# A change to a kernel

A Trainium2 kernel in Tile for eight cores. Each change is traced through the code before it is run; then its result is given, and at the end why.

## The inputs

From the reference program:

~~~python
kernel_name = 'mk_conv_attn_hybrid_d2_conv_nhwc96_b0d37e'
~~~

The reference program's inputs, by name, type and shape, before any split over the cores:

~~~text
x: bfloat16 [4, 64, 64, 96]
L0_conv_ln_gamma: bfloat16 [96]
L0_conv_ln_beta: bfloat16 [96]
L0_conv_W_in: bfloat16 [96, 4896]
L0_conv_b_in: bfloat16 [4896]
L0_conv_W_out: bfloat16 [96, 96]
L0_conv_b_out: bfloat16 [96]
L1_attn_Wqkv: bfloat16 [96, 288]
L1_attn_bqkv: bfloat16 [288]
L1_attn_Wff: bfloat16 [96, 96]
L1_attn_bff: bfloat16 [96]
L1_ffn_W1: bfloat16 [384, 96]
L1_ffn_b1: bfloat16 [384]
L1_ffn_W2: bfloat16 [96, 384]
L1_ffn_b2: bfloat16 [96]
~~~

## The kernel

This version passes the check below. Lines that stand in the diff are not repeated here, as marked.

~~~python
import numpy as np
import ml_dtypes
import concourse.bass as bass
from concourse import mybir
from concourse.libnrt import get_dma_mask_from_physical, logical_to_physical_core_id
from concourse.libnrt import PhysicalAddress
BF = mybir.dt.bfloat16
F32 = mybir.dt.float32
F16 = mybir.dt.float16
U16 = mybir.dt.uint16
AL = mybir.AluOpType
AF = mybir.ActivationFunctionType
ET = mybir.EngineType
C = 96
H = 48
T = 4096
CH = 512
NCH = T // CH
NG = 4
GRP = 512
MAGIC = float(3 * 2 ** 30)
def input_shard_spec():
    return {"x": (("core_a", "core_b"), None, None, None)}
def _tables():
    bf = np.zeros((128, 128 + 144 + 96 + 96 + 64 + 96 + 64 * 12), np.float32)
    off = {}
    pos = 0
    def put(name, arr):
        nonlocal pos
        off[name] = (pos, arr.shape[0], arr.shape[1])
        bf[: arr.shape[0], pos:pos + arr.shape[1]] = arr
        pos += arr.shape[1]
    put("ident", np.eye(128, dtype=np.float32))
    ind = np.zeros((128, 144), np.float32)
    for cg in range(3):
        for p in range(128):
            ind[p, cg * 48 + cg * 16 + p // 8] = 1.0
    put("ind", ind)
    j = -1.0 / 96.0
    jhi = float(np.float32(j).astype(ml_dtypes.bfloat16))
    put("jhi", np.full((96, 96), jhi, np.float32))
    put("jlo", np.full((96, 96), j - jhi, np.float32))
    oh = np.zeros((96, 64), np.float32)
    for k in range(8):
        oh[:, k * 8 + k] = 1.0
    put("oh", oh)
    hm = np.zeros((96, 96), np.float32)
    for h in range(6):
        hm[h * 16:(h + 1) * 16, h * 16:(h + 1) * 16] = 0.25
    put("hm", hm)
    sel = np.zeros((8, 8 * 96), np.float32)
    for k in range(8):
        sel[k, k * 96:(k + 1) * 96] = 1.0
    put("sel", sel)
    f = np.zeros((96, 288), np.float32)
    f[:, 0:96] = np.eye(96) - 1.0 / 96.0
    for c in range(96):
        g = c // 3
        f[g * 3:(g + 1) * 3, 96 + c] = 1.0 / (3.0 * T)
    f[:, 192:288] = np.eye(96)
    return bf.astype(ml_dtypes.bfloat16), off, f
def kernel(tc, ins, outs):
    nc = tc.nc
    out = outs[0]
    x = ins["x"]
    tab, off, ftab = _tables()
    tab_d = nc.inline_tensor(tab, name="tab_bf")
    ftab_d = nc.inline_tensor(ftab, name="tab_f32")
    W_in, b_in = ins["L0_conv_W_in"], ins["L0_conv_b_in"]
# ... lines 70 to 101 stand in the diff
    for i, eng in enumerate((nc.sync, nc.scalar, nc.sync, nc.scalar)):
        eng.dma_start(out=xt[:, 2 * i:2 * i + 2], in_=xv[:, 2 * i:2 * i + 2])
    tabs = cp.tile([128, tab.shape[1]], BF, name="tabs")
    nc.gpsimd.dma_start(out=tabs[:], in_=tab_d[:, :])
    ftabs = cp.tile([C, 288], F32, name="ftabs")
    nc.gpsimd.dma_start(out=ftabs[:], in_=ftab_d[:, :])
    def K(name):
        o, r, n = off[name]
        return tabs[0:r, o:o + n]
    ident = K("ident")
# ... lines 112 to 126 stand in the diff
    betab = cp.tile([C, 1], BF, name="betab")
    nc.scalar.dma_start(out=betab[:], in_=ins["L0_conv_ln_beta"].rearrange("(n o) -> n o", o=1))
    Wo = cp.tile([H, 2, C], BF, name="Wo")
    nc.sync.dma_start(out=Wo[:, 0, :], in_=ins["L0_conv_W_out"][bass.ds(hb_sp * H, H), :])
# ... lines 131 to 209 stand in the diff
            nc.tensor.matmul(zp[:], W1[:], xT[:, m * CH:(m + 1) * CH], start=True, stop=True)
            nc.vector.tensor_copy(z[:, m * CH:(m + 1) * CH], zp[:])
            sq = wp.tile([C, CH], BF, name="sq")
            nc.scalar.activation(sq[:], zp[:], AF.Square)
# ... lines 214 to 309 stand in the diff
            nc.sync.dma_start(out=ubc[:, cg, :],
                              in_=du[H + cg * 16:H + (cg + 1) * 16, c0 + 1:c0 + 1 + CH].rearrange("(a o) t -> a o t", o=1).to_broadcast([16, 8, CH]))
        yp = ytile([H, CH], "yp")
        for cg in range(3):
            def proj(base, name):
                p = big(name)
# ... lines 316 to 329 stand in the diff
            for sh in range(2):
                init = 0.0 if m == 0 else prev[cg][:, sh, CH - 1:CH]
                nc.vector.tensor_tensor_scan(g[:, sh, :], ap_[:, sh, :], bp_[:, sh, :], init, AL.mult, AL.add)
            prev[cg] = g
            cgp = wp.tile([128, 2, CH], BF, name="cgp")
            eng = nc.gpsimd if (m * 3 + cg) % 2 == 0 else nc.vector
            eng.tensor_tensor(cgp[:], c_s[:], g[:], AL.mult)
            for sh in range(2):
                nc.tensor.matmul(yp[:], ind[:, cg, :], cgp[:, sh, :],
                                 start=(cg == 0 and sh == 0), stop=(cg == 2 and sh == 1))
# ... lines 340 to 408 stand in the diff
        y1 = wp.tile([128, 4, C], F16, name="y1")
# ... lines 410 to 421 stand in the diff
            if r == 0:
                cnt = 0
                for s in range(1, 8):
                    ps = logical_to_physical_core_id(arm.logical + s, arm.node_id_4)
                    cnt += bin(get_dma_mask_from_physical(ps, arm.pa.phys)).count("1")
                cc.wait_inc(sem, cnt, acquire=[gath[:]])
                for s in range(8):
                    src = fin[:] if s == 0 else gath[:, s, grp, :]
                    for kk in range(2):
                        nc.gpsimd.dma_start(out=ov[s // 2, 2 * grp + kk, s % 2],
                                            in_=src[kk * 64:(kk + 1) * 64, :])
            else:
                pa, mask = peer(arm, 0)
                cc.remote_dma(gath[:, r, grp, :], fin[:], remote_sem=sem,
                              pid=pa.pnc, routing_id=pa.rid, dma_engine_mask=mask)
~~~

## The check

Each version is built for the chip and then run in the instruction-level simulator with its race detector on. The run must end, and the outputs must be finite and agree with the reference within bounds. A version can fail by a data race, a semaphore race, a deadlock, NaN or inf, wrong values, a read of memory that it has not written, or a refusal by the build. The simulator fills memory that was never written with NaN and refuses most reads of bytes that still belong to an earlier tile. Tile gives a tile its slot at its first write; tiles of one tag take their slots in the order in which the code first writes them, while other ready work may be reordered; a deadlock over slots is found when the kernel is built. The race detector takes semaphore waits and drains, with what follows from them, as order. Queue order serves between TensorE's matmuls and transposes, except in the row-tile case below; on another engine it does not order a compute instruction's write after an earlier compute instruction's read, whatever the distance. It also counts as data races, when nothing orders them, two engines on one PSUM bank and 32-partition quadrant, reads included; two matmuls from different row tiles of one tiling mode into one bank and quadrant; and two Pool instructions in which different Q7 cores both read or both write the same 16 partitions, the cores being counted from each operand's start partition. A wait on an engine's compute instruction covers its earlier compute instructions. Most reads of SBUF or PSUM bytes last written under another tensor's name are refused, padding included.

## Change 1, to the kernel above

~~~diff
--- before.py
+++ after.py
@@ -70,32 +70,24 @@
     with (
         tc.sbuf_pool(name="const", bufs=1) as cp,
         tc.sbuf_pool(name="work", bufs=2) as wp,
-        tc.psum_pool(name="psb", bufs=2) as psb,
-        tc.psum_pool(name="psm", bufs=1) as psm,
     ):
-        def big(name):
-            return psb.tile([128, 2, 512], F32, name=name, tag="big")
-        def misc(shape, dt, name):
-            return psm.tile(shape, dt, name=name, tag="misc", bufs=2)
-        def ytile(shape, name):
-            return psm.tile(shape, F32, name=name, tag="y", bufs=1)
         yo = cp.tile([H, NG * GRP], BF, name="yo")
         s1o = cp.tile([C, C], BF, name="s1o")
         gath = cp.tile([128, 8, NG, 384], BF, name="gath")
         with tc.collective(
             replica_groups=[list(range(8))],
             shared_outs=[yo[:], s1o[:], gath[:]],
-            sems=9,
+            sems=6 + NG,
         ) as cc:
             body(nc, tc, cc, ins, out, x, tab, off, tab_d, ftab_d, W_in, b_in,
-                 cp, wp, psb, psm, big, misc, ytile, yo, s1o, gath)
+                 cp, wp, yo, s1o, gath)
 def peer(arm, rank):
     logical = arm.logical - arm.logical % 8 + rank
     phys = logical_to_physical_core_id(logical, arm.node_id_4)
     pa = PhysicalAddress.from_phys(phys, node_id=arm.node_id_4)
     return pa, get_dma_mask_from_physical(arm.pa.phys, phys)
 def body(nc, tc, cc, ins, out, x, tab, off, tab_d, ftab_d, W_in, b_in,
-         cp, wp, psb, psm, big, misc, ytile, yo, s1o, gath):
+         cp, wp, yo, s1o, gath):
     nc.scalar.preload_act_table_set("natural_log_exp_and_others")
     xt = cp.tile([128, 8, 4, C], BF, name="xt")
     xv = x.rearrange("b h w c -> (b h w) c").rearrange("(m p j) c -> p m j c", p=128, j=4)
@@ -112,15 +104,19 @@
     i96 = ident[0:C, 0:C]
     hb_sp = nc.sync.partition_id() % 2
     hb_pe = nc.tensor.partition_id() % 2
-    NW = 2 * H + H + 3 * 768
+    NW = 3 * H + 3 * 768
     W = cp.tile([C + 1, NW], BF, name="W")
     b_in2 = b_in.rearrange("(o n) -> o n", o=1)
-    spans = [(2 * C, H, 0, 48), (0, H, H, 48), (C, H, 2 * H, 48),
-             (3 * C, 768, 3 * H, 768), (3 * C + 1536, 768, 3 * H + 768, 768),
-             (3 * C + 3072, 768, 3 * H + 1536, 768)]
-    for base, n, dst, step in spans:
-        nc.sync.dma_start(out=W[0:C, dst:dst + n], in_=W_in[:, bass.ds(hb_sp * step + base, n)])
-        nc.sync.dma_start(out=W[C:C + 1, dst:dst + n], in_=b_in2[:, bass.ds(hb_sp * step + base, n)])
+    big_in = W_in[:, 3 * C:].rearrange("c (k n) -> c k n", k=3)
+    big_b = b_in2[:, 3 * C:].rearrange("c (k n) -> c k n", k=3)
+    for base, dst in ((2 * C, 0), (0, H)):
+        nc.sync.dma_start(out=W[0:C, dst:dst + H], in_=W_in[:, bass.ds(hb_sp * H + base, H)])
+        nc.sync.dma_start(out=W[C:C + 1, dst:dst + H], in_=b_in2[:, bass.ds(hb_sp * H + base, H)])
+    Wv = W[:, 3 * H:].rearrange("c (k n) -> c k n", k=3)
+    nc.sync.dma_start(out=Wv[0:C], in_=big_in[:, :, bass.ds(hb_sp * 768, 768)])
+    nc.sync.dma_start(out=Wv[C:C + 1], in_=big_b[:, :, bass.ds(hb_sp * 768, 768)])
+    nc.sync.dma_start(out=W[0:C, 2 * H:3 * H], in_=W_in[:, bass.ds(hb_sp * H + C, H)])
+    nc.sync.dma_start(out=W[C:C + 1, 2 * H:3 * H], in_=b_in2[:, bass.ds(hb_sp * H + C, H)])
     AO, BO, CO = 3 * H, 3 * H + 768, 3 * H + 1536
     gam8 = cp.tile([8, C], BF, name="gam8")
     nc.scalar.dma_start(out=gam8[:], in_=ins["L0_conv_ln_gamma"].rearrange("(o n) -> o n", o=1).to_broadcast([8, C]))
@@ -131,79 +127,119 @@
     nc.sync.dma_start(out=Wo[:, 1, :], in_=ins["L0_conv_W_out"][bass.ds(H - hb_sp * H, H), :])
     Ib = cp.tile([C + 1, C], BF, name="Ib")
     nc.vector.tensor_copy(Ib[0:C, :], i96)
-    nc.scalar.dma_start(out=Ib[C:C + 1, :], in_=ins["L0_conv_b_out"].rearrange("(o n) -> o n", o=1))
+    nc.gpsimd.dma_start(out=Ib[C:C + 1, :], in_=ins["L0_conv_b_out"].rearrange("(o n) -> o n", o=1))
     Wqkv = cp.tile([C + 1, 288], BF, name="Wqkv")
-    nc.scalar.dma_start(out=Wqkv[0:C, :], in_=ins["L1_attn_Wqkv"][:, :])
-    nc.scalar.dma_start(out=Wqkv[C:C + 1, :], in_=ins["L1_attn_bqkv"].rearrange("(o n) -> o n", o=1))
+    nc.gpsimd.dma_start(out=Wqkv[0:C, :], in_=ins["L1_attn_Wqkv"][:, :])
+    nc.gpsimd.dma_start(out=Wqkv[C:C + 1, :], in_=ins["L1_attn_bqkv"].rearrange("(o n) -> o n", o=1))
     Wff = cp.tile([C, C], BF, name="Wff")
-    nc.scalar.dma_start(out=Wff[:], in_=ins["L1_attn_Wff"][:, :])
+    nc.gpsimd.dma_start(out=Wff[:], in_=ins["L1_attn_Wff"][:, :])
     bff = cp.tile([1, C], BF, name="bff")
-    nc.scalar.dma_start(out=bff[:], in_=ins["L1_attn_bff"].rearrange("(o n) -> o n", o=1))
+    nc.gpsimd.dma_start(out=bff[:], in_=ins["L1_attn_bff"].rearrange("(o n) -> o n", o=1))
     w1 = cp.tile([128, 3, C], BF, name="w1")
-    nc.scalar.dma_start(out=w1[:], in_=ins["L1_ffn_W1"].rearrange("(b p) c -> p b c", p=128))
+    nc.gpsimd.dma_start(out=w1[:], in_=ins["L1_ffn_W1"].rearrange("(b p) c -> p b c", p=128))
     w2 = cp.tile([C, 384], BF, name="w2")
-    nc.scalar.dma_start(out=w2[:], in_=ins["L1_ffn_W2"][:, :])
+    nc.gpsimd.dma_start(out=w2[:], in_=ins["L1_ffn_W2"][:, :])
     b1 = cp.tile([128, 3, 1], BF, name="b1")
-    nc.scalar.dma_start(out=b1[:], in_=ins["L1_ffn_b1"].rearrange("(b p o) -> p b o", p=128, o=1))
+    nc.gpsimd.dma_start(out=b1[:], in_=ins["L1_ffn_b1"].rearrange("(b p o) -> p b o", p=128, o=1))
     b2 = cp.tile([128, C], BF, name="b2")
-    nc.scalar.dma_start(out=b2[:], in_=ins["L1_ffn_b2"].rearrange("(o n) -> o n", o=1).to_broadcast([128, C]))
-    eps = cp.tile([128, 3], F32, name="eps")
+    nc.gpsimd.dma_start(out=b2[:], in_=ins["L1_ffn_b2"].rearrange("(o n) -> o n", o=1).to_broadcast([128, C]))
+    eps = cp.tile([128, 2], F32, name="eps")
     nc.vector.memset(eps[:, 0:1], 1e-5)
     nc.vector.memset(eps[:, 1:2], 1e-3)
-    nc.vector.memset(eps[:, 2:3], 0.0)
     ones = cp.tile([128, 128], BF, name="ones")
     nc.vector.memset(ones[:], 1.0)
+    onef = cp.tile([1, C], F32, name="onef")
+    nc.vector.memset(onef[:], 1.0)
     xT = cp.tile([C + 1, T], BF, name="xT")
-    xn = cp.tile([C + 1, T], BF, name="xn")
+    xn = cp.tile([C + 1, T], F16, name="xn")
     ua = cp.tile([C + 1, NG * GRP], BF, name="ua")
     nc.gpsimd.memset(xT[C:C + 1, :], 1.0)
     nc.gpsimd.memset(xn[C:C + 1, :], 1.0)
     nc.gpsimd.memset(ua[C:C + 1, :], 1.0)
+    du = cp.tile([C, T + 1], F16, name="du")
+    nc.vector.memset(du[:, 0:1], 0.0)
+    gd = cp.tile([H, T], F16, name="gd")
+    ysb = cp.tile([H, 2, NG * GRP], BF, name="ysb")
+    tsb = cp.tile([C, NG * GRP], BF, name="tsb")
+    M = cp.tile([C + 1, C], BF, name="M")
+    W1T = cp.tile([C, 3, 128], F16, name="W1T")
+    W2T = cp.tile([128, 3, C], F16, name="W2T")
+    b1f = cp.tile([128, 3], F32, name="b1f")
+    b2h = cp.tile([128, C], F16, name="b2h")
+    WqT = cp.tile([C, C + 1], BF, name="WqT")
+    s1 = cp.tile([C, C], BF, name="s1")
+    n1 = cp.tile([C, C], BF, name="n1")
+    e97 = cp.tile([1, C + 1], BF, name="e97")
+    nc.vector.memset(e97[:], 0.0)
+    nc.vector.memset(e97[:, C:C + 1], 1.0)
     def q_mul(ap16):
         u = ap16.bitcast(U16)
         nc.vector.tensor_scalar(u, u, MAGIC, MAGIC, AL.add, AL.subtract)
-    G = misc([C, C], F32, "G")
-    S = ytile([C, 1], "S")
+    def norm(src, dst, n, alloc, evac):
+        zc = alloc([C, n], "zc")
+        nc.tensor.matmul(zc[:], i96, src, start=True, stop=False)
+        nc.tensor.matmul(zc[:], K("jhi"), src, start=False, stop=False)
+        nc.tensor.matmul(zc[:], K("jlo"), src, start=False, stop=True)
+        sq = wp.tile([C, n], BF, name="sq2")
+        nc.scalar.activation(sq[:], zc[:], AF.Square)
+        zs = wp.tile([C, n], BF, name="zs")
+        evac(zs[:], zc[:])
+        vs = alloc([1, n], "vv")
+        nc.tensor.matmul(vs[:], ones[0:C, 0:1], sq[:], start=True, stop=True)
+        lv = wp.tile([1, n], F32, name="lv2")
+        nc.scalar.activation(lv[:], vs[:], AF.Ln, bias=eps[0:1, 0:1], scale=1.0 / 96.0)
+        rf = wp.tile([1, n], F32, name="rf2")
+        nc.scalar.activation(rf[:], lv[:], AF.Exp, scale=-0.5)
+        rb = alloc([C, n], "rb")
+        nc.tensor.matmul(rb[:], onef[:], rf[:], start=True, stop=True)
+        nc.vector.tensor_tensor(dst, zs[:], rb[:], AL.mult)
+    with (
+        tc.psum_pool(name="psb", bufs=2) as psb,
+        tc.psum_pool(name="psm", bufs=1) as psm,
+    ):
+        scan_phase(**{k: v for k, v in locals().items()})
+    with tc.psum_pool(name="pst", bufs=1) as pst:
+        tail_phase(**{k: v for k, v in locals().items() if k not in ("psb", "psm")})
+def scan_phase(nc, tc, cc, ins, cp, wp, psb, psm, yo, s1o, xt, K, ident, i96, hb_pe, W, AO, BO, CO,
+               gam8, betab, Wo, Ib, Wqkv, Wff, bff, w1, w2, b1, b2, eps, ones, xT, xn, ua, du, gd, ysb, tsb,
+               M, W1T, W2T, b1f, b2h, WqT, s1, n1, e97, q_mul, norm, ftabs, **_):
+    def big(name):
+        return psb.tile([128, 2, CH], F32, name=name, tag="big")
+    def misc(shape, dt, name):
+        return psm.tile(shape, dt, name=name, tag="misc", bufs=2)
+    def ytile(shape, name):
+        return psm.tile(shape, F32, name=name, tag="y", bufs=1)
+    bst = cp.tile([C, 8, 6], F32, name="bst")
     for m in range(8):
+        tp = psb.tile([C, 4, 128], BF, name="tp", tag="big") if m % 2 else misc([C, 4, 128], BF, "tp")
         for j in range(4):
-            t = xt[:, m, j, :]
-            nc.tensor.matmul(G[:], t, t, start=(m + j == 0), stop=(m == 7 and j == 3))
-            nc.tensor.matmul(S[:], t, ones[:, 0:1], start=(m + j == 0), stop=(m == 7 and j == 3))
+            nc.tensor.transpose(tp[:, j, :], xt[:, m, j, :], ident)
+        nc.vector.bn_stats(bst[:, m, :], tp[:].rearrange("c j p -> c (j p)"))
+        nc.scalar.copy(xT[0:C, m * CH:(m + 1) * CH].rearrange("c (p j) -> c j p", j=4), tp[:])
     st = cp.tile([C, 8], F32, name="st")
-    gd_ = cp.tile([C, C], F32, name="gdiag")
-    nc.vector.scalar_tensor_tensor(gd_[:], G[:], 1.0, ftabs[:, 192:288], AL.mult, AL.mult, accum_out=st[:, 0:1])
-    nc.vector.tensor_copy(st[:, 1:2], S[:])
+    nc.vector.bn_aggr(st[:, 0:2], bst[:].rearrange("c a b -> c (a b)"))
+    nc.vector.scalar_tensor_tensor(st[:, 1:2], st[:, 0:1], st[:, 0:1], st[:, 1:2], AL.mult, AL.add)
     gs = misc([C, 2], F32, "gs")
     nc.tensor.matmul(gs[:], ftabs[:, 96:192], st[:, 0:2], start=True, stop=True)
     nc.vector.tensor_copy(st[:, 2:4], gs[:])
-    nc.vector.tensor_tensor(st[:, 4:5], st[:, 3:4], st[:, 3:4], AL.mult)
-    nc.vector.tensor_tensor(st[:, 4:5], st[:, 2:3], st[:, 4:5], AL.subtract)
-    nc.scalar.activation(st[:, 5:6], st[:, 4:5], AF.Ln, bias=eps[0:C, 0:1])
+    nc.vector.scalar_tensor_tensor(st[:, 4:5], st[:, 2:3], st[:, 2:3], st[:, 3:4], AL.mult, AL.subtract)
+    nc.scalar.activation(st[:, 5:6], st[:, 4:5], AF.Ln, bias=eps[0:C, 0:1], scale=-1.0)
     nc.scalar.activation(st[:, 6:7], st[:, 5:6], AF.Exp, scale=-0.5)
-    nc.vector.scalar_tensor_tensor(st[:, 7:8], st[:, 3:4], -1.0, st[:, 6:7], AL.mult, AL.mult)
-    W1 = cp.tile([C + 1, C], BF, name="Wcen")
+    W1 = cp.tile([C + 1, C], F16, name="Wcen")
     nc.vector.tensor_scalar(W1[0:C, :], ftabs[:, 0:96], st[:, 6:7], None, AL.mult)
+    nc.vector.scalar_tensor_tensor(st[:, 7:8], st[:, 2:3], -1.0, st[:, 6:7], AL.mult, AL.mult)
     po = misc([1, C], F32, "po")
     nc.tensor.matmul(po[:], st[:, 7:8], ftabs[:, 0:96], start=True, stop=True)
     nc.vector.tensor_copy(W1[C:C + 1, :], po[:])
-    for m in range(8):
-        tp = misc([C, 4, 128], BF, "tp")
-        for j in range(4):
-            nc.tensor.transpose(tp[:, j, :], xt[:, m, j, :], ident)
-        dst = xT[0:C, m * CH:(m + 1) * CH].rearrange("c (p j) -> c j p", j=4)
-        if m % 2 == 0:
-            nc.vector.tensor_copy(dst, tp[:])
-        else:
-            nc.scalar.copy(dst, tp[:])
-    selg = cp.tile([8, 8, C], BF, name="selg")
+    selg = cp.tile([8, 8, C], F16, name="selg")
     nc.vector.tensor_tensor(selg[:], K("sel").rearrange("p (a b) -> p a b", a=8),
                             gam8[:, None, :].to_broadcast([8, 8, C]), AL.mult)
     betaf = cp.tile([C, 1], F32, name="betaf")
     nc.vector.tensor_copy(betaf[:], betab[:])
-    z = cp.tile([C, T], BF, name="z")
+    z = cp.tile([C, T], F16, name="z")
     oh = K("oh").rearrange("p (a b) -> p a b", a=8)
-    for grp in ((0, 2), (2, 8)):
-        lo, hi = grp
+    last_exp = [None]
+    def layer_norm(lo, hi):
         vs = ytile([8, CH], "vs")
         for m in range(lo, hi):
             zp = misc([C, CH], F32, "zp")
@@ -214,96 +250,63 @@
             nc.tensor.matmul(vs[:], oh[:, m, :], sq[:], start=(m == lo), stop=(m == hi - 1))
         lv = wp.tile([8, CH], F32, name="lv", bufs=1)
         nc.scalar.activation(lv[:], vs[:], AF.Ln, bias=eps[0:8, 1:2], scale=1.0 / 96.0)
-        rf = wp.tile([8, CH], F32, name="rf", bufs=1)
-        nc.scalar.activation(rf[:], lv[:], AF.Exp, scale=-0.5)
-        rh = wp.tile([8, 2, CH], BF, name="rh", bufs=1)
-        nc.vector.tensor_copy(rh[:, 0, :], rf[:])
-        nc.vector.tensor_tensor(rh[:, 1, :], rf[:], rh[:, 0, :], AL.subtract)
+        rf = wp.tile([8, CH], F16, name="rf", bufs=1)
+        last_exp[0] = nc.scalar.activation(rf[:], lv[:], AF.Exp, scale=-0.5)
         for m in range(lo, hi):
             rb = misc([C, CH], F32, "rb")
-            nc.tensor.matmul(rb[:], selg[:, m, :], rh[:, 0, :], start=True, stop=False)
-            nc.tensor.matmul(rb[:], selg[:, m, :], rh[:, 1, :], start=False, stop=True)
+            nc.tensor.matmul(rb[:], selg[:, m, :], rf[:], start=True, stop=True)
             sl = slice(m * CH, (m + 1) * CH)
             nc.vector.tensor_tensor(xn[0:C, sl], z[:, sl], rb[:], AL.mult)
             nc.vector.tensor_scalar(xn[0:C, sl], xn[0:C, sl], betaf[:], None, AL.add)
-    du = cp.tile([C, T + 1], BF, name="du")
-    nc.vector.memset(du[:, 0:1], 0.0)
-    gd = cp.tile([H, T], BF, name="gd")
-    for m in range(8):
-        sl = slice(m * CH, (m + 1) * CH)
-        dup = misc([C, CH], F32, "dup")
-        nc.tensor.matmul(dup[:], W[:, 0:C], xn[:, sl], start=True, stop=True)
-        nc.scalar.copy(du[:, m * CH + 1:(m + 1) * CH + 1], dup[:])
-    for m in range(8):
-        sl = slice(m * CH, (m + 1) * CH)
-        gp = misc([H, CH], F32, "gp")
-        nc.tensor.matmul(gp[:], W[:, C:C + H], xn[:, sl], start=True, stop=True)
-        gsb = wp.tile([H, CH], BF, name="gsb")
-        nc.scalar.activation(gsb[:], gp[:], AF.Sigmoid)
-        nc.gpsimd.tensor_tensor(gd[:, sl], gsb[:], du[0:H, m * CH + 1:(m + 1) * CH + 1], AL.mult)
-    w1h = cp.tile([128, 3, C], F16, name="w1h")
-    nc.vector.tensor_copy(w1h[:], w1[:])
-    q_mul(w1h[:])
-    w1b = cp.tile([128, 3, C], BF, name="w1b")
-    nc.vector.tensor_copy(w1b[:], w1h[:])
-    W1T = cp.tile([C, 3, 128], F16, name="W1T")
-    w2h = cp.tile([C, 384], F16, name="w2h")
-    nc.vector.tensor_copy(w2h[:], w2[:])
-    q_mul(w2h[:])
-    w2b = cp.tile([C, 384], BF, name="w2b")
-    nc.vector.tensor_copy(w2b[:], w2h[:])
-    W2T = cp.tile([128, 3, C], F16, name="W2T")
-    for b in range(3):
-        tp = misc([C, 128], BF, "tw1")
-        nc.tensor.transpose(tp[:], w1b[:, b, :], ident)
-        nc.vector.tensor_copy(W1T[:, b, :], tp[:])
-        tp2 = misc([128, C], BF, "tw2")
-        nc.tensor.transpose(tp2[:], w2b[:, b * 128:(b + 1) * 128], i96)
-        nc.vector.tensor_copy(W2T[:, b, :], tp2[:])
-    b1h = cp.tile([128, 3], F16, name="b1h")
-    nc.vector.tensor_copy(b1h[:], b1[:, :, 0])
-    q_mul(b1h[:])
-    b1f = cp.tile([128, 3], F32, name="b1f")
-    nc.vector.tensor_copy(b1f[:], b1h[:])
-    b2h = cp.tile([128, C], F16, name="b2h")
-    nc.vector.tensor_copy(b2h[:], b2[:])
-    q_mul(b2h[:])
-    WqT = cp.tile([C, C + 1], BF, name="WqT")
-    tq = misc([C, C + 1], BF, "tq")
-    nc.tensor.transpose(tq[:], Wqkv[:, 0:C], ident[0:C + 1, 0:C + 1])
-    nc.vector.tensor_copy(WqT[:], tq[:])
-    ysb = cp.tile([H, 2, NG * GRP], BF, name="ysb")
-    tsb = cp.tile([C, NG * GRP], BF, name="tsb")
+            dup = misc([C, CH], F32, "dup")
+            nc.tensor.matmul(dup[:], W[:, 0:C], xn[:, sl], start=True, stop=True)
+            nc.scalar.copy(du[:, m * CH + 1:(m + 1) * CH + 1], dup[:])
+    def gates():
+        for m in range(8):
+            sl = slice(m * CH, (m + 1) * CH)
+            gp = misc([H, CH], F32, "gp")
+            nc.tensor.matmul(gp[:], W[:, C:C + H], xn[:, sl], start=True, stop=True)
+            gsb = wp.tile([H, CH], F16, name="gsb")
+            sg = nc.scalar.activation(gsb[:], gp[:], AF.Sigmoid)
+            tc.add_manual_dep(sg.ins, last_exp[0].ins.name,
+                              mybir.DependencyInfo(mybir.DependencyClass.NoSync, mybir.DependencyReason.DATA),
+                              reason="one activation table switch")
+            nc.vector.tensor_tensor(gd[:, sl], gsb[:], du[0:H, m * CH + 1:(m + 1) * CH + 1], AL.mult)
+    def post_weights():
+        w1h = cp.tile([128, 3, C], F16, name="w1h")
+        nc.vector.tensor_copy(w1h[:], w1[:])
+        q_mul(w1h[:])
+        w1b = cp.tile([128, 3, C], BF, name="w1b")
+        nc.vector.tensor_copy(w1b[:], w1h[:])
+        w2h = cp.tile([C, 384], F16, name="w2h")
+        nc.vector.tensor_copy(w2h[:], w2[:])
+        q_mul(w2h[:])
+        w2b = cp.tile([C, 384], BF, name="w2b")
+        nc.vector.tensor_copy(w2b[:], w2h[:])
+        for b in range(3):
+            tp = misc([C, 128], BF, "tw1")
+            nc.tensor.transpose(tp[:], w1b[:, b, :], ident)
+            nc.vector.tensor_copy(W1T[:, b, :], tp[:])
+            tp2 = misc([128, C], BF, "tw2")
+            nc.tensor.transpose(tp2[:], w2b[:, b * 128:(b + 1) * 128], i96)
+            nc.vector.tensor_copy(W2T[:, b, :], tp2[:])
+        b1h = cp.tile([128, 3], F16, name="b1h")
+        nc.vector.tensor_copy(b1h[:], b1[:, :, 0])
+        q_mul(b1h[:])
+        nc.vector.tensor_copy(b1f[:], b1h[:])
+        nc.vector.tensor_copy(b2h[:], b2[:])
+        q_mul(b2h[:])
+        tq = misc([C, C + 1], BF, "tq")
+        nc.tensor.transpose(tq[:], Wqkv[:, 0:C], ident[0:C + 1, 0:C + 1])
+        nc.vector.tensor_copy(WqT[:], tq[:])
     kvp = psm.tile([C, C], F32, name="kvp", tag="kv", bufs=1)
     ind = K("ind").rearrange("p (a b) -> p a b", a=3)
     prev = [None, None, None]
     xTv = xT[:].rearrange("c (k h w) -> c k h w", h=2, w=256)
-    def norm(src, dst, name):
-        zc = misc([C, GRP], F32, "zc" + name)
-        nc.tensor.matmul(zc[:], i96, src, start=True, stop=False)
-        nc.tensor.matmul(zc[:], K("jhi"), src, start=False, stop=False)
-        nc.tensor.matmul(zc[:], K("jlo"), src, start=False, stop=True)
-        sq = wp.tile([C, GRP], BF, name="sq2")
-        nc.scalar.activation(sq[:], zc[:], AF.Square)
-        zs = wp.tile([C, GRP], BF, name="zs")
-        nc.vector.tensor_copy(zs[:], zc[:])
-        vs = misc([1, GRP], F32, "vv" + name)
-        nc.tensor.matmul(vs[:], ones[0:C, 0:1], sq[:], start=True, stop=True)
-        lv = wp.tile([1, GRP], F32, name="lv2")
-        nc.scalar.activation(lv[:], vs[:], AF.Ln, bias=eps[0:1, 0:1], scale=1.0 / 96.0)
-        rf = wp.tile([1, GRP], F32, name="rf2")
-        nc.scalar.activation(rf[:], lv[:], AF.Exp, scale=-0.5)
-        rh = wp.tile([1, 2, GRP], BF, name="rh2")
-        nc.vector.tensor_copy(rh[:, 0, :], rf[:])
-        nc.vector.tensor_tensor(rh[:, 1, :], rf[:], rh[:, 0, :], AL.subtract)
-        rb = misc([C, GRP], F32, "rb" + name)
-        nc.tensor.matmul(rb[:], ones[0:1, 0:C], rh[:, 0, :], start=True, stop=False)
-        nc.tensor.matmul(rb[:], ones[0:1, 0:C], rh[:, 1, :], start=False, stop=True)
-        nc.vector.tensor_tensor(dst, zs[:], rb[:], AL.mult)
-    for m in range(NCH):
+    def chunk(m):
         c0 = m * CH
-        dbc = wp.tile([128, 3, CH], BF, name="dbc")
-        ubc = wp.tile([128, 3, CH], BF, name="ubc")
+        dbc = wp.tile([128, 3, CH], F16, name="dbc")
+        ubc = wp.tile([128, 3, CH], F16, name="ubc")
         for cg in range(3):
             nc.sync.dma_start(out=dbc[:, cg, :],
                               in_=du[cg * 16:(cg + 1) * 16, c0:c0 + CH].rearrange("(a o) t -> a o t", o=1).to_broadcast([16, 8, CH]))
@@ -316,14 +319,14 @@
                 for sh in range(2):
                     o = base + cg * 256 + sh
                     nc.tensor.matmul(p[:, sh, :], W[:, o:o + 255:2], xn[:, c0:c0 + CH], start=True, stop=True)
-                sb = wp.tile([128, 2, CH], BF, name=name + "s")
+                sb = wp.tile([128, 2, CH], F16, name=name + "s")
                 nc.scalar.copy(sb[:], p[:])
                 return sb
             a_s = proj(AO, "pa")
             b_s = proj(BO, "pb")
-            ap_ = wp.tile([128, 2, CH], BF, name="ap_")
+            ap_ = wp.tile([128, 2, CH], F16, name="ap_")
             nc.vector.tensor_tensor(ap_[:], a_s[:], dbc[:, cg:cg + 1, :].to_broadcast([128, 2, CH]), AL.mult)
-            bp_ = wp.tile([128, 2, CH], BF, name="bp_")
+            bp_ = wp.tile([128, 2, CH], F16, name="bp_")
             nc.gpsimd.tensor_tensor(bp_[:], b_s[:], ubc[:, cg:cg + 1, :].to_broadcast([128, 2, CH]), AL.mult)
             c_s = proj(CO, "pc")
             g = wp.tile([128, 2, CH], BF, name="g%d" % cg)
@@ -340,69 +343,87 @@
         nc.vector.tensor_tensor(ysb[:, :, m * 256:(m + 1) * 256],
                                 yp[:].rearrange("c (h w) -> c h w", h=2),
                                 gd[:, c0:c0 + CH].rearrange("c (h w) -> c h w", h=2), AL.mult)
-        if m % 2 == 1:
-            grp = m // 2
-            gs_ = slice(grp * GRP, (grp + 1) * GRP)
-            for arm in tc.SwitchCoreId([ET.Pool], n=128):
-                r = arm.logical % 8
-                pa, mask = peer(arm, r ^ 1)
-                cc.remote_dma(yo[:, gs_], ysb[:, 1 - r % 2, gs_], remote_sem=cc.sems[grp],
-                              pid=pa.pnc, routing_id=pa.rid, dma_engine_mask=mask)
-            cc.wait_inc(cc.sems[grp], 16, acquire=[yo[:, gs_]])
-            tp = misc([C, GRP], F32, "tps")
-            nc.tensor.matmul(tp[:], Ib[:], xTv[:, 2 * grp:2 * grp + 2, bass.ds(hb_pe, 1), :], start=True, stop=False)
-            nc.tensor.matmul(tp[:], Wo[:, 0, :], ysb[:, bass.ds(hb_pe, 1), gs_], start=False, stop=False)
-            nc.tensor.matmul(tp[:], Wo[:, 1, :], yo[:, gs_], start=False, stop=True)
-            nc.scalar.copy(tsb[:, gs_], tp[:])
-            norm(tsb[:, gs_], ua[0:C, gs_], "a")
-            kvt = big("kvt")
-            for s in range(4):
-                nc.tensor.matmul(kvt[:, s // 2, (s % 2) * 192:(s % 2) * 192 + 192],
-                                 ua[:, grp * GRP + s * 128:grp * GRP + (s + 1) * 128], Wqkv[:, C:3 * C], start=True, stop=True)
-            kvs = wp.tile([128, 2, 384], BF, name="kvs")
-            nc.scalar.copy(kvs[:], kvt[:, :, 0:384])
-            for s in range(4):
-                kk = kvs[:, s // 2, (s % 2) * 192:(s % 2) * 192 + 96]
-                vv = kvs[:, s // 2, (s % 2) * 192 + 96:(s % 2) * 192 + 192]
-                nc.tensor.matmul(kvp[:], vv, kk, start=(grp == 0 and s == 0), stop=(grp == 3 and s == 3))
-    s1 = cp.tile([C, C], BF, name="s1")
+    def send(idx, k0, k1):
+        cs = slice(k0 * 256, k1 * 256)
+        for arm in tc.SwitchCoreId([ET.Pool], n=128):
+            r = arm.logical % 8
+            pa, mask = peer(arm, r ^ 1)
+            cc.remote_dma(yo[:, cs], ysb[:, 1 - r % 2, cs], remote_sem=cc.sems[idx],
+                          pid=pa.pnc, routing_id=pa.rid, dma_engine_mask=mask)
+        cc.wait_inc(cc.sems[idx], 16, acquire=[yo[:, cs]])
+    def post(k0, k1):
+        n = (k1 - k0) * 256
+        cs = slice(k0 * 256, k1 * 256)
+        tp = misc([C, n], F32, "tps")
+        nc.tensor.matmul(tp[:], Ib[:], xTv[:, k0:k1, bass.ds(hb_pe, 1), :], start=True, stop=False)
+        nc.tensor.matmul(tp[:], Wo[:, 0, :], ysb[:, bass.ds(hb_pe, 1), cs], start=False, stop=False)
+        nc.tensor.matmul(tp[:], Wo[:, 1, :], yo[:, cs], start=False, stop=True)
+        nc.scalar.copy(tsb[:, cs], tp[:])
+        norm(tsb[:, cs], ua[0:C, cs], n, lambda sh, nm: misc(sh, F32, nm), nc.vector.tensor_copy)
+        kvt = big("kvt")
+        nt = n // 128
+        for s in range(nt):
+            nc.tensor.matmul(kvt[:, s // 2, (s % 2) * 192:(s % 2) * 192 + 192],
+                             ua[:, k0 * 256 + s * 128:k0 * 256 + (s + 1) * 128], Wqkv[:, C:3 * C], start=True, stop=True)
+        kvs = wp.tile([128, 2, 384], BF, name="kvs")
+        nc.scalar.copy(kvs[:, 0:nt // 2, :], kvt[:, 0:nt // 2, 0:384])
+        for s in range(nt):
+            kk = kvs[:, s // 2, (s % 2) * 192:(s % 2) * 192 + 96]
+            vv = kvs[:, s // 2, (s % 2) * 192 + 96:(s % 2) * 192 + 192]
+            nc.tensor.matmul(kvp[:], vv, kk, start=(k0 == 0 and s == 0), stop=(k1 == 8 and s == nt - 1))
+    layer_norm(0, 2)
+    chunk(0)
+    layer_norm(2, 8)
+    gates()
+    post_weights()
+    chunk(1)
+    chunk(2)
+    send(0, 0, 2)
+    chunk(3)
+    post(0, 2)
+    chunk(4)
+    send(1, 2, 4)
+    chunk(5)
+    post(2, 4)
+    chunk(6)
+    send(2, 4, 6)
+    chunk(7)
+    send(3, 6, 8)
+    post(4, 6)
+    post(6, 8)
     nc.vector.tensor_tensor(s1[:], kvp[:], K("hm"), AL.mult)
     for arm in tc.SwitchCoreId([ET.Pool], n=128):
         pa, mask = peer(arm, (arm.logical % 8) ^ 1)
-        cc.remote_dma(s1o[:], s1[:], remote_sem=cc.sems[4], pid=pa.pnc, routing_id=pa.rid, dma_engine_mask=mask)
-    cc.wait_inc(cc.sems[4], 16, acquire=[s1o[:]])
+        cc.remote_dma(s1o[:], s1[:], remote_sem=cc.sems[5], pid=pa.pnc, routing_id=pa.rid, dma_engine_mask=mask)
+    cc.wait_inc(cc.sems[5], 16, acquire=[s1o[:]])
     n1p = misc([C, C], F32, "n1p")
     nc.tensor.matmul(n1p[:], s1[:], Wff[:], start=True, stop=False)
     nc.tensor.matmul(n1p[:], s1o[:], Wff[:], start=False, stop=True)
-    n1 = cp.tile([C, C], BF, name="n1")
     nc.vector.tensor_copy(n1[:], n1p[:])
-    e97 = cp.tile([1, C + 1], BF, name="e97")
-    nc.vector.memset(e97[:], 0.0)
-    nc.vector.memset(e97[:, C:C + 1], 1.0)
     mp = misc([C + 1, C], F32, "mp")
     nc.tensor.matmul(mp[:], WqT[:], n1[:], start=True, stop=False)
     nc.tensor.matmul(mp[:], e97[:], bff[:], start=False, stop=True)
-    M = cp.tile([C + 1, C], BF, name="M")
     nc.vector.tensor_copy(M[:], mp[:])
+def tail_phase(nc, tc, cc, out, cp, wp, pst, gath, i96, tsb, ua, M, W1T, W2T, b1f, b2h, q_mul, norm, **_):
     for grp in range(NG):
         gs_ = slice(grp * GRP, (grp + 1) * GRP)
-        t2p = misc([C, GRP], F32, "t2p")
+        t2p = pst.tile([C, GRP], F32, name="t2p")
         nc.tensor.matmul(t2p[:], i96, tsb[:, gs_], start=True, stop=False)
         nc.tensor.matmul(t2p[:], M[:], ua[:, gs_], start=False, stop=True)
         t2 = wp.tile([C, GRP], BF, name="t2")
         nc.scalar.copy(t2[:], t2p[:])
         xq = wp.tile([C, GRP], F16, name="xq")
-        norm(t2[:], xq[:], "f")
+        norm(t2[:], xq[:], GRP, lambda sh, nm: pst.tile(sh, F32, name=nm), nc.vector.tensor_copy)
         q_mul(xq[:])
         h1 = wp.tile([128, 3, GRP], F16, name="h1", bufs=1)
         h2 = wp.tile([128, 3, GRP], F16, name="h2")
         for b in range(3):
-            hp = psb.tile([128, GRP], F32, name="hp", tag="big")
+            hp = pst.tile([128, GRP], F32, name="hp", bufs=2)
             nc.tensor.matmul(hp[:], W1T[:, b, :], xq[:], start=True, stop=True)
             nc.scalar.copy(h1[:, b, :], hp[:])
             nc.vector.tensor_scalar(h2[:, b, :], h1[:, b, :], b1f[:, b:b + 1], 0.0, AL.add, AL.max)
         q_mul(h2[:])
-        yq = ytile([128, 4, C], "yq")
+        yq = pst.tile([128, 4, C], F32, name="yq")
         for j in range(4):
             for b in range(3):
                 nc.tensor.matmul(yq[:, j, :], h2[:, b, j:GRP:4], W2T[:, b, :], start=(b == 0), stop=(b == 2))
@@ -410,12 +431,12 @@
         nc.scalar.copy(y1[:], yq[:])
         y2 = wp.tile([128, 4, C], F16, name="y2")
         nc.vector.tensor_tensor(y2[:], y1[:], b2h[:, None, :].to_broadcast([128, 4, C]), AL.add)
-        rs = misc([128, 4, C], F32, "rs")
+        rs = pst.tile([128, 4, C], F32, name="rs")
         for j in range(4):
             nc.tensor.matmul(rs[:, j, :], t2[:, j:GRP:4], i96, start=True, stop=True)
         fin = wp.tile([128, 384], BF, name="fin", bufs=4)
         nc.vector.tensor_tensor(fin[:].rearrange("p (a b) -> p a b", a=4), rs[:], y2[:], AL.add)
-        sem = cc.sems[5 + grp]
+        sem = cc.sems[6 + grp]
         ov = out.rearrange("b h w c -> b (h w c)").rearrange("b (k h q e) -> b k h q e", k=8, h=2, q=64)
         for arm in tc.SwitchCoreId([ET.Pool], n=128):
             r = arm.logical % 8
~~~

### Trace

1. The diff, hunk by hunk.
 - Hunk 70: PSUM pools leave `kernel`; `sems=6 + NG` = 10.
 - Hunk 112: the W loads are regrouped, still on `nc.sync`.
 - Hunk 131: weight DMAs move to `nc.gpsimd`; `xn`, `du`, `gd` become F16 and are allocated early; `norm` takes `alloc`; two PSUM scopes call `scan_phase` and `tail_phase`; statistics go to `bn_stats`/`bn_aggr`.
 - Hunk 214: `gates`, `post_weights` and `chunk` become functions; `du` is written inside `layer_norm`, `gd` inside `gates`.
 - Hunk 316: F16 operand tiles.
 - Hunk 340: `send`, `post`, a new call order, and semaphore 5 for `s1o`.
 - Hunk 410: `rs` from `pst`; `cc.sems[6 + grp]`.

2. PSUM space. Scan phase: `big` is [128, 2, 512] F32, 4 KiB or two banks, times 2 = 4; `misc` 2; `y` 1; `kv` 1. The total is 8. Tail phase: `t2p`, `zc`, `vv`, `rb`, `yq` and `rs` take one bank each, and `hp` takes two: 8 again. The Trainium skill's PSUM page gives eight banks per partition, so both scopes fit exactly.

3. Semaphores. Does any index collide or overrun? `send` uses 0, 1, 2, 3; the state exchange uses 5; the tail uses 6 to 9. Index 4 is unused, and the last index is 9 of 10. Each `send` has one `remote_dma` and one `wait_inc(cc.sems[idx], 16, ...)` over the same columns. No two waits share a semaphore.

4. W layout. `big_in` splits 2304 columns after 3C as k=3 of 1536... the count needs a check: the old spans start at 288, 288+1536 and 288+3072, each with step 768. Hence k=3 of n=1536, and `bass.ds(hb_sp * 768, 768)` picks the same half. `Wv` starts at 144 with three runs of 768, matching AO=144, BO=912, CO=1680. The (2C→0), (0→H), (C→2H) pieces also match.

5. Function arguments. `locals().items()` is the outermost iterable of the comprehension, so it is evaluated in `body`. The named parameters of both phases are locals of `body` or the bound pool. `norm` reads `eps`, `ones`, `onef` and `K` by closure. This closes.

6. Statistics. The new `st[:, 0:2]` holds the mean and mean² + variance. The unchanged table has `f[g * 3:(g + 1) * 3, 96 + c] = 1.0 / (3.0 * T)`, which suited sums over T = 4096 positions. The new inputs are already averaged, so both group moments come out 4096 times too small. The scale error is nearly uniform over groups, and the following layer norm divides most of it out; what remains is a wrong mean subtraction. Whether that exceeds the bounds depends on the input data, so this is a possible fault of value.

7. `norm` operands. `onef` [1, 96] F32 and `rf` [1, n] F32 give `rb` [96, n] in PSUM; `onef` is memset before use. `nc.vector.tensor_tensor(dst, zs[:], rb[:], AL.mult)` has one PSUM input, which the skill's PSUM page allows. No fault here.

8. Moved reads of `du`. `layer_norm(0, 2)` runs m = 0 and 1 and copies `dup` into columns 1 to 512 and 513 to 1024; column 0 is memset. `chunk(0)` reads 0:512 and 1:513, all written. `xn` columns 0 to 511 are written by m = 0, and the ones row by `nc.gpsimd.memset`. So the scan inputs of the first chunk have a writer ahead of them.

9. Moved read of `gd`. Is it written before `chunk(0)` needs it? The end of `chunk(m)` is `nc.vector.tensor_tensor(ysb[:, :, m * 256:(m + 1) * 256], yp[:]..., gd[:, c0:c0 + CH]..., AL.mult)`. For m = 0 it reads `gd[:, 0:512]`.
 The only writer of `gd` is `nc.vector.tensor_tensor(gd[:, sl], gsb[:], du[0:H, ...], AL.mult)` inside `gates()`. The allocation `gd = cp.tile([H, T], F16, name="gd")` has no memset; the nearby memset covers `du[:, 0:1]` only.

10. The order of calls is `layer_norm(0, 2)`, `chunk(0)`, `layer_norm(2, 8)`, `gates()`, `post_weights()`, `chunk(1)`. The function definitions emit nothing; the calls do. Thus the read of `gd[:, 0:512]` is traced before any write of `gd`. Dependencies follow the traced order, so the later write in `gates` at m = 0 becomes a write after that read, and cannot supply it. Could the scheduler lift the gate write above it? That would break the traced write-after-read order, so no.
 In the old version both `du` and `gd` were completed for all eight m before the chunk loop; removing that block took away the producer for the first chunk. Chunk 1 reads 512:1024 and chunk 7 reads 3584:4096, after `gates()` has written all 4096 columns. Only the first trip lacks its data, and it lacks it on every schedule.

11. Remaining places, briefly. The manual edge in `gates` joins two ScalarE instructions, the Sigmoid and the last Exp, in the direction the data already has. `post(0, 2)` follows `send(0, 0, 2)`, so `yo[:, 0:512]` has its wait. `post` with k0=0, k1=2 gives n = 512, nt = 4, and writes `kvt` columns 0 to 383 of both halves, exactly what `kvs` copies. `kvp` starts at k0=0, s=0 and stops at k1=8, s=3. `s1`, `n1`, `e97` and `M` are written before their reads.

12. Weighing. The moment scale of step 6 could move values, but only finite ones and only at the comparison. The read in step 10 comes first and is certain: VectorE reads 512 columns on 48 partitions of `gd` that no instruction has written. If such a read were let through, NaN would enter `ysb[:, :, 0:256]`; the check refuses a read of memory never written before that matters. The forecast is failure by an unwritten read.

Verdict before the run: it reads memory that it has not written, or goes out of bounds (chance of passing: 4 in 100).

### Result

The version read memory that it had not written, or went out of bounds.

~~~text
concourse.bass_interp.WorkerFailure: Worker process crashed during simulation: 1 (exit code 1), 2 (exit code 1), 3 (exit code 1), 4 (exit code 1), 5 (exit code 1), 6 (exit code 1), 7 (exit code 1), 8 (exit code 1)
Worker 1 raised RuntimeError: Attempt to read data for sbuf tensor gd_169 (id: 31) accessed memory that's uninitialized
(The other workers' errors are in this exception's `raised`, and on stderr.)
~~~

## Trying a fix

Steps 9 and 10 hold: `gd_169` is the tile `gd`, read by `chunk(0)` before `gates()`. Parking `yp` in SBUF and multiplying after `gates()` keeps chunk 0 early and its PSUM slot free. Step 6's divisor is also real: averaged moments need 1/3, so the table is mended too.

~~~diff
--- before.py
+++ after.py
@@ -57,5 +57,5 @@
     for c in range(96):
         g = c // 3
-        f[g * 3:(g + 1) * 3, 96 + c] = 1.0 / (3.0 * T)
+        f[g * 3:(g + 1) * 3, 96 + c] = 1.0 / 3.0
     f[:, 192:288] = np.eye(96)
     return bf.astype(ml_dtypes.bfloat16), off, f
@@ -304,4 +304,10 @@
     prev = [None, None, None]
     xTv = xT[:].rearrange("c (k h w) -> c k h w", h=2, w=256)
+    y0 = cp.tile([H, CH], F32, name="y0")
+    def gate(m, y):
+        c0 = m * CH
+        nc.vector.tensor_tensor(ysb[:, :, m * 256:(m + 1) * 256],
+                                y[:].rearrange("c (h w) -> c h w", h=2),
+                                gd[:, c0:c0 + CH].rearrange("c (h w) -> c h w", h=2), AL.mult)
     def chunk(m):
         c0 = m * CH
@@ -341,7 +347,8 @@
                 nc.tensor.matmul(yp[:], ind[:, cg, :], cgp[:, sh, :],
                                  start=(cg == 0 and sh == 0), stop=(cg == 2 and sh == 1))
-        nc.vector.tensor_tensor(ysb[:, :, m * 256:(m + 1) * 256],
-                                yp[:].rearrange("c (h w) -> c h w", h=2),
-                                gd[:, c0:c0 + CH].rearrange("c (h w) -> c h w", h=2), AL.mult)
+        if m == 0:
+            nc.vector.tensor_copy(y0[:], yp[:])
+        else:
+            gate(m, yp)
     def send(idx, k0, k1):
         cs = slice(k0 * 256, k1 * 256)
@@ -376,4 +383,5 @@
     layer_norm(2, 8)
     gates()
+    gate(0, y0)
     post_weights()
     chunk(1)
~~~

Every read of `gd` now follows `gates()`, and `ysb[:, :, 0:256]` is written before `send(0, 0, 2)`. The copy frees the single `y` slot for `vs` of `layer_norm(2, 8)`, so no slot cycle arises. `y0` adds 2 KiB per partition. With 1/3 the group moments have their true scale. The main risk is a later fault that the first read hid, in the F16 and BF16 values or the tail. Chance of passing: 77 in 100.

The patched version passed the check.

The run confirms that with chunk 0's gating moved behind `gates()` every read is of written memory and the outputs agree. It does not prove the divisor `1.0 / 3.0`, which no run tested alone, and the patched version was not run on a chip. The patch cures the fault and keeps chunk 0's scan ahead of `layer_norm(2, 8)`. It costs the tile `y0` and one VectorE copy, and gives up no part of the change.

## Why change 1 failed

Tile takes dependencies from the traced order, so a write traced after a read waits for it and cannot feed it; the refusal of unwritten bytes comes from the check. Before the change, the gate loop stood complete ahead of the chunk loop.

A chip would be harmed: the first 256 columns of each half of `ysb` would hold `yp` multiplied by whatever SBUF held in the gate tile, and they feed `yo` and `tps`.

The trace in hindsight. Steps 9 and 10 decided it, and they hold.

Step 6 claims more than the code supports. "Both group moments come out 4096 times too small" holds, but "The scale error is nearly uniform over groups" depends on input data that is not shown. The squared group mean comes out 4096 squared times too small, so the computed variance is nearly the group's mean square over 4096. The 1e-5 bias in `AF.Ln, bias=eps[0:C, 0:1]` then counts as about 0.04 against that mean square, so the scale error varies with each group's mean and variance. The table fault itself is real, and the patched version has `1.0 / 3.0`. How far the outputs would have moved was not run.

Step 5 rests on how Python evaluates the comprehension's iterable, which is sound. Step 2's sum of 8 banks in each scope recounts correctly, and the patched version leaves it as it was, since `y0` lies in SBUF.

Step 4 has a wrong number: `big_in` splits 3 times 1536 = 4608 columns after 3C, and 2304 is the part that one core loads; its conclusion about the layout stands.

Step 11's "in the direction the data already has" is false for the gates of m = 0 and 1. Their `xn` comes from the Exp of `layer_norm(0, 2)`, while `last_exp[0]` is by then the Exp of `layer_norm(2, 8)`, so their data gives no such order. The `misc` tiles already do: `gp` of m = 0 is first written after `dup` of m = 7, which needs that later Exp. The edge agrees with this order, and the patched version keeps it.

To carry over. When a producer loop is turned into a function and a consumer's first trip is called ahead of it, list every tile that trip reads to its last statement, and check that the bytes it reads are written earlier in the traced order.
